# A change to a kernel

A Trainium2 kernel in raw Bass. Each change is traced through the code before it is run; then its result is given, and at the end why.

## The inputs

From the reference program:

~~~python
kernel_name = 'mk_adj_resnorm_d1_adj_512_ba9077'
_drawn_inputs = setup_inputs
def setup_inputs(seed: int = 0):
    np.random.seed(seed)
    _w = jnp.asarray
    def _rec_inputs():
        import jax
        import jax.numpy as jnp
        _gk = jax.random.key(seed)
        x = 7.22e-05 + 1 * jax.random.normal(jax.random.fold_in(_gk, 1), (128, 64, 512), jnp.float32)
        _a = jax.random.bernoulli(jax.random.fold_in(_gk, 2), 0.125, (64, 64))
        _a = jnp.logical_or(_a, jnp.swapaxes(_a, -1, -2))
        _a = jnp.logical_or(_a, jnp.eye(64, dtype=bool))
        adj = _a.astype(jnp.int32)
        return x, adj
    x, adj = _rec_inputs()
    def _L0_gnn_setup():
        import jax, jax.numpy as jnp
        import numpy as np
        LEAKY_ALPHA = 0.01
        NEG_INF = -1000000000.0
        LN_EPS = 1e-05
        def _gat_heads(x, adj, W, a):
            O = W.shape[-1]
            Wh = jnp.einsum('bnf,hfo->bhno', x, W)
            f1 = jnp.einsum('bhno,ho->bhn', Wh, a[:, :O])
            f2 = jnp.einsum('bhno,ho->bhn', Wh, a[:, O:])
            e = f1[:, :, :, None] + f2[:, :, None, :]
            e = jnp.where(e > 0, e, LEAKY_ALPHA * e)
            e = jnp.where(adj[None, None] > 0, e, NEG_INF)
            attn = jax.nn.softmax(e, axis=-1)
            return jnp.einsum('bhnm,bhmo->bhno', attn, Wh)
        key = jax.random.key(seed)
        ks = jax.random.split(key, 10)
        B, N, F_in, F_hid, H, F_out, D_ff = (8, 2048, 512, 512, 4, 512, 512)
        s = 0.05
        return {'enc_inputs': jax.random.normal(ks[0], (B, N, F_in), jnp.float32), 'adj': jax.random.randint(ks[1], (N, N), 0, 2, jnp.int32), 'W_heads': jax.random.normal(ks[2], (H, F_in, F_hid), jnp.float32) * s, 'a_heads': jax.random.normal(ks[3], (H, 2 * F_hid), jnp.float32) * s, 'W_out': jax.random.normal(ks[4], (H * F_hid, F_out), jnp.float32) * s, 'a_out': jax.random.normal(ks[5], (2 * F_out,), jnp.float32) * s, 'w1': jax.random.normal(ks[6], (F_out, D_ff), jnp.float32) * s, 'b1': jnp.zeros((D_ff,), jnp.float32), 'w2': jax.random.normal(ks[7], (D_ff, F_out), jnp.float32) * s, 'b2': jnp.zeros((F_out,), jnp.float32), 'ln_gamma': jnp.ones((F_out,), jnp.float32), 'ln_beta': jnp.zeros((F_out,), jnp.float32)}
    _L0_gnn_all = _L0_gnn_setup()
    _L0_gnn_in = {k: v for k, v in _L0_gnn_all.items() if k in ('W_heads', 'a_heads', 'W_out', 'a_out', 'w1', 'b1', 'w2', 'b2', 'ln_gamma', 'ln_beta', )}
    del _L0_gnn_all
    return {
        "x": x,
        "adj": adj,
        "L0_gnn_W_heads": _L0_gnn_in["W_heads"],
        "L0_gnn_a_heads": _L0_gnn_in["a_heads"],
        "L0_gnn_W_out": _L0_gnn_in["W_out"],
        "L0_gnn_a_out": _L0_gnn_in["a_out"],
        "L0_gnn_w1": _L0_gnn_in["w1"],
        "L0_gnn_b1": _L0_gnn_in["b1"],
        "L0_gnn_w2": _L0_gnn_in["w2"],
        "L0_gnn_b2": _L0_gnn_in["b2"],
        "L0_gnn_ln_gamma": _L0_gnn_in["ln_gamma"],
        "L0_gnn_ln_beta": _L0_gnn_in["ln_beta"],
    }
def setup_inputs(seed=0):
    import zlib
    import numpy as np
    out = dict(_drawn_inputs(seed))
    spreads = {'L0_gnn_b1': (0.0, 0.1),
     'L0_gnn_b2': (0.0, 0.1),
     'L0_gnn_ln_gamma': (1.0, 0.2),
     'L0_gnn_ln_beta': (0.0, 0.1)}
    factors = {}
    for name, (base, spread) in spreads.items():
        noise = np.random.default_rng([zlib.crc32(name.encode()), seed]).standard_normal(out[name].shape)
        drawn = base * np.exp(spread * noise) if base else spread * noise
        out[name] = jnp.asarray(drawn.astype(out[name].dtype))
    for name, factor in factors.items():
        out[name] = (out[name] * factor).astype(out[name].dtype)
    return out
~~~

## The kernel

This version passes the check below. Parts that the changes do not touch are left out, as marked.

~~~python
from contextlib import ExitStack
import numpy as np
def build(nc, x, x_t, adj, w_heads, a_heads, w_out, a_out, w1, b1, w2, b2, gamma, beta, mid, out):
    import concourse.bass as bass
    from concourse import mybir
    F32, F32R = mybir.dt.float32, mybir.dt.float32r
    ALU, ACT = mybir.AluOpType, mybir.ActivationFunctionType
    AX = mybir.AxisListType.X
    P = 128
    N = adj.shape[0]
    NH, F, O = w_heads.shape
    FT = F // P
    OT = O // P
    CB = 4
    CP = CB // 2
    T = CB * N
    CHUNKS = x.shape[0] // T
    TILES = NH * OT
    GQ = FT * CP
    LAG = 3
    RING = LAG + 1
    ALPHA = 0.01
    MASKED, OPEN = -1.0e9, 3.0e38
    DT = w1.shape[1] // P
    EPS = 1e-5
# ... lines 26 to 29 left out
    with ExitStack() as ctx:
        def sb(name, shape, dt=F32):
            return ctx.enter_context(nc.sbuf_tensor(name, shape, dt))
        def sem(name):
            return ctx.enter_context(nc.semaphore(name))
        with nc.sbuf_tensor("wh_raw", [P, NH, FT, O], F32) as wh_raw, \
                nc.sbuf_tensor("wo_raw", [P, TILES, O], F32) as wo_raw:
            pass
        with ExitStack() as feed_forward:
            def sb_ff(name, shape, dt=F32):
                return feed_forward.enter_context(nc.sbuf_tensor(name, shape, dt))
            with nc.sbuf_tensor("w1_raw", [P, FT, DT * P], F32) as w1_raw, \
                    nc.sbuf_tensor("w2_raw", [P, DT, F], F32) as w2_raw:
# ... lines 43 to 61 left out
        attn_t_hi = sb("attn_t_hi", [P, CP, NH, P], F32R)
        attn_t_lo = sb("attn_t_lo", [P, CP, NH, P], F32R)
        wo_hi = sb("wo_hi", [P, TILES, O], F32R)
        u = sb("u", [P, FT, 2 * NH])
        a_row = sb("a_row", [P, 2, O])
        x_dup = sb("x_dup", [P, F])
        attn = sb("attn", [P, CP, NH, 2, N])
        g_hi = sb("g_hi", [P, NH, FT, T], F32R)
        g_lo = sb("g_lo", [P, NH, FT, T], F32R)
        h_full = sb("h_full", [P, 2, T])
        h_hi = sb("h_hi", [P, RING, T], F32R)
        h_lo = sb("h_lo", [P, RING, T], F32R)
        logits = sb("logits", [P, CP, 2 * NH])
        logits2 = sb("logits2", [P, 2, CP])
        attn2 = sb("attn2", [P, CP, N])
        attn2_bd = sb("attn2_bd", [P, CP, P])
        attn2_t_hi = sb("attn2_t_hi", [P, CP, P], F32R)
        attn2_t_lo = sb("attn2_t_lo", [P, CP, P], F32R)
        t_hi = sb("t_hi", [P, O], F32R)
        t_lo = sb("t_lo", [P, O], F32R)
        o_buf = sb("o_buf", [P, O])
        row_max = sb("row_max", [P, CP * NH])
        row_sum = sb("row_sum", [P, CP * NH])
# ... lines 85 to 92 left out
        inv_std = sb("inv_std", [P, 2, CP])
        eps = sb("eps", [P, 1])
        ident = sb("ident", [P, P])
        same_batch = sb("same_batch", [P, P])
        node_ident = sb("node_ident", [P, N])
        with nc.sbuf_tensor("adj_i", [P, N], mybir.dt.int32) as adj_i:
            pass
        limit = sb("limit", [P, N])
        def bank(name):
            return ctx.enter_context(nc.psum_tensor(name, [P, 512], F32))
        t_ps = [[bank(f"t_ps{k}{p}") for p in range(CP)] for k in range(2)]
        h_ps = [bank(f"h_ps{k}") for k in range(2)]
        x_ps = [bank(f"x_ps{k}") for k in range(2)]
# ... lines 106 to 111 left out
        x_in, x_t_in, mid_out = sem("x_in"), sem("x_t_in"), sem("mid_out")
        const_step, const_done, limit_done = sem("const_step"), sem("const_done"), sem("limit_done")
        wh_hi_done, wh_lo_done, u_done = sem("wh_hi_done"), sem("wh_lo_done"), sem("u_done")
        wo_hi_done, wo_lo_done = sem("wo_hi_done"), sem("wo_lo_done")
        x_hi_done, x_lo_done = sem("x_hi_done"), sem("x_lo_done")
        logits_ps, logits_sb = sem("logits_ps"), sem("logits_sb")
        diag_done, spread_ps, scores_done, exps_done = (
            sem("diag_done"), sem("spread_ps"), sem("scores_done"), sem("exps_done"))
        attn_done, attn_t_ps, attn_t_hi_done, attn_t_lo_done = (
            sem("attn_done"), sem("attn_t_ps"), sem("attn_t_hi_done"), sem("attn_t_lo_done"))
        front_step = sem("front_step")
        g_ps, g_hi_done, g_lo_done = sem("g_ps"), sem("g_hi_done"), sem("g_lo_done")
# ... lines 124 to 145 left out
        stats_done, inv_done = [sem(f"stats_done{k}") for k in range(2)], [sem(f"inv_done{k}") for k in range(2)]
        scaled, aggr_turn = sem("scaled"), sem("aggr_turn")
        block = ctx.enter_context(nc.Block())
        attn_flat = attn[:, :, :, :, :].rearrange("p a h d n -> p (a h d n)")
        attn_g = attn[:, :, :, :, :].rearrange("p a h d n -> p (a h) d n")
        scores_g, attn_copy = attn_g[:, :, 0, :], attn_g[:, :, 1, :]
        HALF = TILES // 2
        a_all = wo_raw[:, HALF:HALF + 2 * NH, :]
        HEAD_TILES = NH * FT
        def after(eng, what, count):
            if not isinstance(count, int) or count > 0:
                eng.wait_ge(what, count)
        LAST = CHUNKS - 1
        LAYERS_TILES, LAYERS_PAIRS = CHUNKS * TILES, CHUNKS * CP
        first_of = lambda c: isinstance(c, int) and c == 0
        def chunks(eng, iteration):
            iteration(0, 0, first=True, last=False)
            iteration(1, 1, first=False, last=False)
            with eng.Fori(1, CHUNKS // 2 - 1, 1) as i:
                iteration(i * 2, 0, first=False, last=False)
                iteration(i * 2 + 1, 1, first=False, last=False)
            iteration(CHUNKS - 2, 0, first=False, last=False)
            iteration(CHUNKS - 1, 1, first=False, last=True)
        @block.sync
        def _(sp):
            for half in range(2):
                sp.dma_start(adj_i[half * N:(half + 1) * N, :], adj).then_inc(adj_in, 16)
            def load_wo(k):
                part = slice(k * HALF, (k + 1) * HALF)
                sp.dma_start(wo_raw[:, part, :], w_out.rearrange("(v p) o -> p v o", p=P)[:, part, :])\
                    .then_inc(wo_in[k], 16)
            def load_x(c, b):
                after(sp, x_lo_done, c * CB + b)
                for half in range(2):
                    sp.dma_start(x_dup[half * N:(half + 1) * N, :],
                                 x[bass.ts(c * CB + b, N), :]).then_inc(x_in, 16)
            def load_x_t(c, p):
                if p == 0:
                    after(sp, attn_t_ps, c * CP)
                sp.dma_start(attn_flat[:, p * F:(p + 1) * F], x_t[bass.ts(c * CP + p, P), :])\
                    .then_inc(x_t_in, 16)
            def front(c):
                for p in range(CP):
                    load_x_t(c, p)
                for b in range(CB):
                    load_x(c, b)
            def tail(c):
                for p in range(CP):
                    sp.wait_ge(o_elu, c * CP + p + 1)
                    sp.dma_start(mid[bass.ts(c * CP + p, P), :], o_buf[:, :]).then_inc(mid_out, 16)
            def iteration(c, par, first, last):
                if not last:
                    front(c + 1)
                if last:
                    sp.wait_ge(g_ps, CHUNKS * GQ)
                    load_o(0, 0)
                    load_o(1, 1)
                    sp.wait_ge(h_ps_done, LAST * TILES + 2 * OT)
                    sp.dma_start(w1_raw[:, :, :], w1.rearrange("(a p) d -> p a d", p=P)).then_inc(w_in, 16)
                    sp.dma_start(w2_raw[:, :, :], w2.rearrange("(a p) f -> p a f", p=P)).then_inc(w_in, 16)
                if not first:
                    tail(c - 1)
            def load_o(c, par):
                after(sp, ot_ps_done, (c - 1) * CP)
                after(sp, ob_done, (c - 1) * CP)
                sp.wait_ge(mid_out, (c + 1) * CP * 16)
                sp.dma_start(o_in[:, par, :, :], mid_v[:, bass.ds(c * CP, CP), :]).then_inc(o_load[par], 16)
            def load_x_again(c, par):
                after(sp, xb_done, (c - 1) * CP)
                sp.dma_start(x_again[:, par, :, :], x_v[:, bass.ds(c * CP, CP), :]).then_inc(x_load[par], 16)
            def save(c):
                for p in range(CP):
                    sp.wait_ge(res_done, c * CP + p + 1)
                    sp.dma_start(out[bass.ts(c * CP + p, P), :], res[:, p, :]).then_inc(store[p], 16)
            def ff_iteration(c, par, first, last):
                if not last and not first:
                    load_o(c + 1, 1 - par)
                    load_x_again(c + 1, 1 - par)
                if isinstance(c, int) and c == 1:
                    tail(LAST)
                if not first:
                    save(c - 1)
            for p in range(CP):
                load_x_t(0, p)
            load_x(0, 0)
            for h in range(NH):
                sp.dma_start(a_all[:, 2 * h:2 * h + 2, :].rearrange("p k o -> p (k o)"),
                             a_heads[h:h + 1, :].partition_broadcast(P)).then_inc(a_heads_in[h], 16)
                sp.dma_start(wh_raw[:, h, :, :], w_heads[h].rearrange("(a p) o -> p a o", p=P))\
                    .then_inc(wh_in[h], 16)
                if h > 0:
                    load_x(0, h)
            load_wo(0)
            sp.dma_start(a_row[:, :, :].rearrange("p a o -> p (a o)"),
                         a_out[0:1, :].partition_broadcast(P)).then_inc(a_row_in, 16)
            sp.dma_start(b1_col[:, :], b1).then_inc(row_in, 16)
            sp.wait_ge(u_done, 2 * HEAD_TILES)
            load_wo(1)
            chunks(sp, iteration)
# ... lines 245 to 253 left out
        @block.tensor
        def _(pe):
            mm, transpose = nc.tensor.matmul, nc.tensor.transpose
            def logits_of(c):
                pe.wait_ge(x_t_in, (c + 1) * CP * 16)
                after(pe, g_lo_done, c * GQ - 1)
                for p in range(CP):
                    for ft in range(FT):
                        last = mm(x_ps[0][:, p * 2 * NH:(p + 1) * 2 * NH],
                                  attn_flat[:, p * F + ft * P:p * F + (ft + 1) * P], u[:, ft, :],
                                  start=ft == 0, stop=ft == FT - 1)
                last.then_inc(logits_ps, 1)
            def spread(c):
                pe.wait_ge(diag_done, c + 1)
                mm(x_ps[0][:, :], same_batch[:, :], scores_g, start=True, stop=True).then_inc(spread_ps, 1)
            def transpose_attn(c, p):
                if p == 0:
                    pe.wait_ge(attn_done, c + 1)
                else:
                    pe.wait_ge(attn_t_lo_done, c * CP + p)
                for h in range(NH):
                    twice = attn[:, p, h, :, :].rearrange("p d n -> p (d n)")
                    last = transpose(x_ps[0][:, h * P:(h + 1) * P], twice, ident[:, :])
                last.then_inc(attn_t_ps, 1)
# ... lines 278 to 322 left out
            def spread2(c, in_loop):
                pe.wait_ge(diag2_done, c + 1)
                if in_loop:
                    pe.wait_ge(g_lo_done, (c + 2) * GQ)
                else:
                    after(pe, o_elu, c * CP)
                mm(x_ps[1][:, 0:P], same_batch[:, :], attn2[:, :, :], start=True, stop=True)\
                    .then_inc(spread2_ps, 1)
            def transpose_attn2(c):
                pe.wait_ge(attn2_done, c + 1)
                for p in range(CP):
                    last = transpose(x_ps[1][:, p * P:(p + 1) * P], attn2_bd[:, p, :], ident[:, :])
                last.then_inc(attn2_t_ps, 1)
            def attend2(c, p):
                pe.wait_ge(t_lo_done, c * CP + p + 1)
                if p == 0:
                    pe.wait_ge(attn2_t_lo_done, c + 1)
                else:
                    pe.wait_ge(o_elu, c * CP + p)
                to = x_ps[1][:, :]
                mm(to, attn2_t_hi[:, p, :], t_hi[:, :], start=True, stop=False)
                mm(to, attn2_t_hi[:, p, :], t_lo[:, :], start=False, stop=False)
                mm(to, attn2_t_lo[:, p, :], t_hi[:, :], start=False, stop=True).then_inc(o_ps, 1)
            def iteration(c, par, first, last):
# ... lines 347 to 353 left out
                for v in range(TILES):
                    if first and v % OT == 0:
                        pe.wait_ge(wh_lo_done, FT * (v // OT + 1))
                    head(c, v)
                    if v >= LAG:
# ... lines 359 to 366 left out
                        if v == 14:
                            attend2(c - 1, 1)
                    if not last:
                        if v == 1:
                            logits_of(c + 1)
                        if v == 6:
                            spread(c + 1)
# ... lines 374 to 377 left out
            def transpose_o(c, par, turn, p):
                if p == 0:
                    pe.wait_ge(o_load[par], turn * 16)
                after(pe, ot_lo_done, c * CP + p)
                for ft in range(FT):
                    last = transpose(ot_ps[:, ft * P:(ft + 1) * P], o_in[:, par, p, ft * P:(ft + 1) * P],
                                     ident[:, :])
                last.then_inc(ot_ps_done, 1)
            def hidden(c, dt):
                if dt == 0:
                    pe.wait_ge(ot_lo_done, (c + 1) * CP)
                after(pe, hid_done, c * DT + dt - 1)
                to = hid_ps[dt % 2][:, 0:T]
                for ft in range(FT):
                    a, b = (w[:, ft, dt * P:(dt + 1) * P] for w in (w1_hi, w1_lo))
                    mm(to, a, ot_hi[:, ft, :], start=ft == 0, stop=False)
                    mm(to, a, ot_lo[:, ft, :], start=False, stop=False)
                    end = mm(to, b, ot_hi[:, ft, :], start=False, stop=ft == FT - 1)
                end.then_inc(hid_ps_done, 1)
            def result(c, p):
                after(pe, y_done, (c - 1) * CP + p + 1)
                if first_of(c):
                    pe.wait_ge(t_lo_done, LAST * CP)
                for dt in range(DT):
                    if p == 0:
                        pe.wait_ge(hid_lo_done, c * DT + dt + 1)
                    a, b = (s[:, dt, p * P:(p + 1) * P] for s in (hid_hi, hid_lo))
                    to = y_ps[p][:, :]
                    mm(to, a, w2_hi[:, dt, :], start=dt == 0, stop=False)
                    mm(to, a, w2_lo[:, dt, :], start=False, stop=False)
                    end = mm(to, b, w2_hi[:, dt, :], start=False, stop=dt == DT - 1)
                end.then_inc(y_ps_done, 1)
# ... lines 410 to 422 left out
                    if not last:
                        transpose_o(c + 1, 1 - par, next_turn, p)
                    result(c, p)
            pe.wait_ge(u_done, 2 * HEAD_TILES)
            pe.wait_ge(const_done, 1)
            logits_of(0)
            spread(0)
            transpose_attn(0, 0)
            transpose_attn(0, 1)
# ... lines 432 to 446 left out
        def _(act):
            copy, exp = ACT.Copy, ACT.Exp
            def g_round(c, q):
                ft, p = q // CP, q % CP
                if q == 0:
                    after(act, h_ps_done, c * TILES)
                act.wait_ge(g_ps, c * GQ + q + 1)
                to = g_hi[:, :, ft, p * P:(p + 1) * P].rearrange("p h (b n) -> p b h n", b=2)
                act.activation(to, g_banks[q % 4][:, :].rearrange("p (b h n) -> p b h n", b=2, h=NH), copy)\
                    .then_inc(g_hi_done, 1)
            def x_round(c, b):
                act.wait_ge(x_in, (c * CB + b + 1) * 32)
                if b == 0:
                    after(act, g_ps, c * GQ)
                act.activation(x_split[:, b, :], x_dup[:, :], copy).then_inc(x_hi_done, 1)
            def exps(c):
                act.wait_ge(scores_done, c + 1)
                act.activation(scores_g, scores_g, exp).then_inc(exps_done, 1)
            def attn_t_round(c, p):
                act.wait_ge(attn_t_ps, c * CP + p + 1)
                after(act, g_ps, c * GQ)
                act.activation(attn_t_hi[:, p, :, :].rearrange("p h n -> p (h n)"), x_ps[0][:, :], copy)\
                    .then_inc(attn_t_hi_done, 1)
            def exps2(c):
                act.wait_ge(scores2_done, c + 1)
                act.activation(attn2[:, :, :], attn2[:, :, :], exp).then_inc(exps2_done, 1)
            def attn2_t_round(c):
                act.wait_ge(attn2_t_ps, c + 1)
                after(act, o_ps, c * CP)
                act.activation(attn2_t_hi[:, :, :].rearrange("p a n -> p (a n)"), x_ps[1][:, 0:CP * P], copy)\
                    .then_inc(attn2_t_hi_done, 1)
            def t_round(c, par, p):
                if p == 0:
                    act.wait_ge(t_done, (c + 1) * TILES)
                after(act, o_ps, c * CP + p)
                act.activation(t_hi[:, :], t_ps[par][p][:, :], copy).then_inc(t_hi_done, 1)
            def out_exp(c, p):
                act.wait_ge(o_ps, c * CP + p + 1)
                act.wait_ge(logits2_done, c + 1)
                after(act, mid_out, (c * CP + p) * 16)
                act.activation(o_buf[:, :], x_ps[1][:, :], exp).then_inc(o_exp, 1)
            def iteration(c, par, first, last):
                for q in range(GQ):
                    g_round(c, q)
                for v in range(TILES):
# ... lines 492 to 505 left out
                        if v == 15:
                            out_exp(c - 1, 1)
                    if not last:
                        if v in (1, 4, 7, 10):
                            x_round(c + 1, v // 3)
                        if v == 8:
                            exps(c + 1)
# ... lines 513 to 519 left out
                    after(act, t_done, c * TILES + v - LAG)
                    act.activation(h_hi[:, v % RING, :], h_full[:, v % 2, :], copy).then_inc(h_hi_done, 1)
            def weights_round(ft):
                act.wait_ge(w_in, 32)
                act.activation(w1_hi[:, ft, :], w1_raw[:, ft, :], copy).then_inc(w_hi_done, 1)
                act.activation(w2_hi[:, ft, :], w2_raw[:, ft, :], copy).then_inc(w_hi_done, 1)
            def ot_round(c, p):
                act.wait_ge(ot_ps_done, c * CP + p + 1)
                after(act, hid_ps_done, c * DT)
                act.activation(ot_hi[:, :, p * P:(p + 1) * P],
                               ot_ps[:, :].rearrange("p (f n) -> p f n", f=FT), copy).then_inc(ot_hi_done, 1)
            def deviation(c, k, ready, done):
                act.wait_ge(ready, (c + 1) * CP)
                act.activation(std[:, k, :], moments[:, k, :, 1], ACT.Sqrt, bias=eps[:, :]).then_inc(done, 1)
# ... lines 534 to 563 left out
            def wo_round(k):
                act.wait_ge(wo_in[k // HALF], 16)
                act.activation(wo_hi[:, k, :], wo_raw[:, k, :], copy).then_inc(wo_hi_done, 1)
            for h in range(NH):
                x_round(0, h)
                act.wait_ge(wh_in[h], 16)
                for ft in range(FT):
                    act.activation(wh_hi[:, h, ft, :], wh_raw[:, h, ft, :], copy).then_inc(wh_hi_done, 1)
            exps(0)
            attn_t_round(0, 0)
            attn_t_round(0, 1)
            chunks(act, iteration)
# ... lines 576 to 583 left out
        def _(dve):
            tt, ts, stt = nc.vector.tensor_tensor, nc.vector.tensor_scalar, nc.vector.scalar_tensor_tensor
            def logits_out(c):
                dve.wait_ge(logits_ps, c + 1)
                after(dve, diag_done, c)
                nc.vector.tensor_copy(logits[:, :, :].rearrange("p a k -> p (a k)"),
                                      x_ps[0][:, 0:CP * 2 * NH]).then_inc(logits_sb, 1)
            def scores(c):
                dve.wait_ge(spread_ps, c + 1)
                dve.wait_ge(logits_sb, c + 1)
                spread_view = x_ps[0][:, :].rearrange("p (a h n) -> p a h n", a=CP, h=NH)
                f1 = logits[:, :, 0:NH].unsqueeze(3).to_broadcast([P, CP, NH, N])
                sc, base = scores_g, c * 6
                tt(attn[:, :, :, 0, :], spread_view, f1, ALU.add).then_inc(front_step, 1)
                dve.wait_ge(front_step, base + 1)
                stt(sc, sc, ALPHA, sc, ALU.mult, ALU.max).then_inc(front_step, 1)
                dve.wait_ge(front_step, base + 2)
                tt(sc, sc, limit[:, :].unsqueeze(1).to_broadcast([P, CP * NH, N]), ALU.min)\
                    .then_inc(front_step, 1)
                dve.wait_ge(front_step, base + 3)
                nc.vector.tensor_reduce(row_max[:, :], sc, AX, ALU.max).then_inc(front_step, 1)
                dve.wait_ge(front_step, base + 4)
                tt(sc, sc, row_max[:, :].unsqueeze(2).to_broadcast([P, CP * NH, N]), ALU.subtract)\
                    .then_inc(scores_done, 1)
            def normalise(c):
                base = c * 6 + 4
                dve.wait_ge(exps_done, c + 1)
                nc.vector.tensor_reduce(row_sum[:, :], scores_g, AX, ALU.add).then_inc(front_step, 1)
                dve.wait_ge(front_step, base + 1)
                nc.vector.reciprocal(row_inv[:, :], row_sum[:, :]).then_inc(front_step, 1)
                dve.wait_ge(front_step, base + 2)
                inv = row_inv[:, :].unsqueeze(2).to_broadcast([P, CP * NH, N])
                tt(attn_copy, scores_g, inv, ALU.mult)
                tt(scores_g, scores_g, inv, ALU.mult).then_inc(attn_done, 1)
            def attn_t_rest(c, p):
                dve.wait_ge(attn_t_hi_done, c * CP + p + 1)
                hi, lo = (s[:, p, :, :].rearrange("p h n -> p (h n)") for s in (attn_t_hi, attn_t_lo))
                tt(lo, x_ps[0][:, :], hi.bitcast(F32), ALU.subtract).then_inc(attn_t_lo_done, 1)
            def g_rest(c, q):
                ft, p = q // CP, q % CP
                dve.wait_ge(g_hi_done, c * GQ + q + 1)
                hi, lo = (s[:, :, ft, p * P:(p + 1) * P].rearrange("p h (b n) -> p b h n", b=2)
                          for s in (g_hi, g_lo))
                tt(lo, g_banks[q % 4][:, :].rearrange("p (b h n) -> p b h n", b=2, h=NH), hi.bitcast(F32),
                   ALU.subtract).then_inc(g_lo_done, 1)
# ... lines 629 to 659 left out
            def normalise2(c):
                base = c * (2 * CP - 1 + 6) + 2 * CP - 1 + 4
                dve.wait_ge(exps2_done, c + 1)
                nc.vector.tensor_reduce(row_sum2[:, :], attn2[:, :, :], AX, ALU.add).then_inc(tail_step, 1)
                dve.wait_ge(tail_step, base + 1)
                nc.vector.reciprocal(row_inv2[:, :], row_sum2[:, :]).then_inc(tail_step, 1)
                dve.wait_ge(tail_step, base + 2)
                for half in range(2):
                    rows = slice(half * N, (half + 1) * N)
                    last = tt(attn2_bd[rows, :, half * N:(half + 1) * N], attn2[rows, :, :],
                              row_inv2[rows, :].unsqueeze(2).to_broadcast([N, CP, N]), ALU.mult)
                last.then_inc(attn2_done, 1)
            def attn2_t_rest(c):
                dve.wait_ge(attn2_t_hi_done, c + 1)
                hi, lo = (s[:, :, :].rearrange("p a n -> p (a n)") for s in (attn2_t_hi, attn2_t_lo))
                tt(lo, x_ps[1][:, 0:CP * P], hi.bitcast(F32), ALU.subtract).then_inc(attn2_t_lo_done, 1)
            def t_rest(c, par, p):
                dve.wait_ge(t_hi_done, c * CP + p + 1)
                tt(t_lo[:, :], t_ps[par][p][:, :], t_hi[:, :].bitcast(F32), ALU.subtract)\
                    .then_inc(t_lo_done, 1)
            def out_elu(c, p):
                dve.wait_ge(o_exp, c * CP + p + 1)
                ts(o_buf[:, :], o_buf[:, :], 1.0, -1.0, ALU.min, ALU.add).then_inc(o_min, 1)
                dve.wait_ge(o_min, c * CP + p + 1)
                tt(o_buf[:, :], x_ps[1][:, :], o_buf[:, :], ALU.max).then_inc(o_elu, 1)
            def iteration(c, par, first, last):
                for q in range(GQ):
                    g_rest(c, q)
                for v in range(TILES):
# ... lines 689 to 710 left out
                        if v == 15:
                            out_elu(c - 1, 1)
                    if not last:
                        if v == 2:
                            logits_out(c + 1)
                        if v == 7:
                            scores(c + 1)
# ... lines 718 to 725 left out
            def weights_rest(ft):
                for k, (raw, hi, lo) in enumerate(((w1_raw, w1_hi, w1_lo), (w2_raw, w2_hi, w2_lo))):
                    dve.wait_ge(w_hi_done, 2 * ft + k + 1)
                    tt(lo[:, ft, :], raw[:, ft, :], hi[:, ft, :].bitcast(F32), ALU.subtract).then_inc(w_lo_done, 1)
            def ot_rest(c, p):
                dve.wait_ge(ot_hi_done, c * CP + p + 1)
                hi, lo = (s[:, :, p * P:(p + 1) * P] for s in (ot_hi, ot_lo))
                tt(lo, ot_ps[:, :].rearrange("p (f n) -> p f n", f=FT), hi.bitcast(F32), ALU.subtract)\
                    .then_inc(ot_lo_done, 1)
            def moments_of(c, k, source, step, ready):
                for p in range(CP):
                    dve.wait_ge(step, c * CP + p + 1)
                    nc.vector.bn_stats(stats[:, k, p, :], source[:, p, :]).then_inc(stats_done[k], 1)
                dve.wait_ge(stats_done[k], (c + 1) * CP)
                dve.sem_inc(aggr_turn, 1)
                for p in range(CP):
                    nc.vector.bn_aggr(moments[:, k, p, :], stats[:, k, p, :]).then_inc(ready, 1)
            def inverse(c, k, done):
                dve.wait_ge(done, c + 1)
                nc.vector.reciprocal(inv_std[:, k, :], std[:, k, :]).then_inc(inv_done[k], 1)
                dve.wait_ge(inv_done[k], c + 1)
            def norms(c, rest1, rest2):
# ... lines 748 to 773 left out
                for p in range(CP):
                    after(dve, store[p], c * 16)
                    dve.wait_ge(mean2_done, c * CP + p + 1)
                    ts(res[:, p, :], z[:, p, :], moments[:, 1, p, 0:1], inv_std[:, 1, p:p + 1],
                       ALU.subtract, ALU.mult).then_inc(res_done, 1)
            def ff_iteration(c, par, first, last):
                if first:
                    scores2(LAST)
                    normalise2(LAST)
                    ot_rest(1, 0)
                    attn2_t_rest(LAST)
                    t_rest(LAST, LAST % 2, 0)
                else:
                    norms(c - 1, True, not last)
            dve.wait_ge(adj_in, 32)
            ts(limit[:, :], adj_i[:, :], 0.0, OPEN, ALU.is_gt, ALU.mult).then_inc(limit_done, 1)
            dve.wait_ge(limit_done, 1)
            ts(limit[:, :], limit[:, :], MASKED, None, ALU.add).then_inc(limit_done, 1)
            dve.wait_ge(limit_done, 2)
            nc.vector.memset(attn2_bd[:, :, :], 0.0)
            for i in range(HEAD_TILES):
                h, ft = i // FT, i % FT
                dve.wait_ge(wh_in[h], 16)
                dve.wait_ge(a_heads_in[h], 16)
                for j in range(2):
                    after(dve, u_done, 2 * i + j - 1)
                    nc.vector.tensor_tensor_reduce(
                        out=h_ps[j][:, :], in0=wh_raw[:, h, ft, :], in1=a_all[:, 2 * h + j, :], scale=1.0, scalar=0.0,
                        op0=ALU.mult, op1=ALU.add, accum_out=u[:, ft, j * NH + h:j * NH + h + 1])\
                        .then_inc(u_done, 1)
            logits_out(0)
            scores(0)
            normalise(0)
            attn_t_rest(0, 0)
            attn_t_rest(0, 1)
            nc.vector.memset(eps[:, :], EPS).then_inc(eps_done, 1)
            chunks(dve, iteration)
            for p in range(CP):
# ... lines 812 to 818 left out
        def _(pool):
            tt = nc.gpsimd.tensor_tensor
            def x_rest(c, b):
                n = c * CB + b
                pool.wait_ge(x_hi_done, n + 1)
                rest = x_split[N:P, b, :]
                tt(rest, x_dup[N:P, :], rest.bitcast(F32), ALU.subtract).then_inc(x_lo_done, 1)
                pool.wait_ge(x_lo_done, n + 1)
            def diagonal(c):
                pool.wait_ge(logits_sb, c + 1)
                pool.wait_ge(logits_ps, c + 1)
                tt(attn[:, :, :, 0, :], logits[:, :, NH:2 * NH].unsqueeze(3).to_broadcast([P, CP, NH, N]),
                   node_ident[:, :].unsqueeze(1).unsqueeze(1).to_broadcast([P, CP, NH, N]), ALU.mult)\
                    .then_inc(diag_done, 1)
            def diagonal2(c):
                pool.wait_ge(logits2_done, c + 1)
                after(pool, attn2_done, c)
                tt(attn2[:, :, :], logits2[:, 1, :].unsqueeze(2).to_broadcast([P, CP, N]),
                   node_ident[:, :].unsqueeze(1).to_broadcast([P, CP, N]), ALU.mult).then_inc(diag2_done, 1)
            def iteration(c, par, first, last):
                for v in range(TILES):
                    pool.wait_ge(h_hi_done, c * TILES + v + 1)
                    tt(h_lo[:, v % RING, :], h_full[:, v % 2, :], h_hi[:, v % RING, :].bitcast(F32),
                       ALU.subtract).then_inc(h_lo_done, 1)
                    if v == 1 and not first:
                        diagonal2(c - 1)
                    if not last:
                        if v in (2, 5, 8, 11):
                            pool.wait_ge(h_lo_done, c * TILES + v + 1)
                            x_rest(c + 1, v // 3)
                        if v == 3:
                            diagonal(c + 1)
            def sums(c, par, turn):
                for p in range(CP):
                    n = c * CP + p
                    pool.wait_ge(o_load[par], turn * 16)
                    after(pool, y_done, n - CP + 1)
                    tt(ob[:, p, :], o_in[:, par, p, :], b2_row[:, :], ALU.add).then_inc(ob_done, 1)
                    pool.wait_ge(x_load[par], turn * 16)
                    after(pool, z_done, n - CP + 1)
                    tt(xb[:, p, :], x_again[:, par, p, :], beta_row[:, :], ALU.add).then_inc(xb_done, 1)
            def ff_iteration(c, par, turn):
                for dt in range(DT):
                    pool.wait_ge(hid_hi_done, c * DT + dt + 1)
                    after(pool, y_ps_done, c * CP)
                    tt(hid_lo[:, dt, :], hid[:, dt % 2, :], hid_hi[:, dt, :].bitcast(F32), ALU.subtract)\
                        .then_inc(hid_lo_done, 1)
                    if first_of(c) and dt == 0:
                        diagonal2(LAST)
                sums(c, par, turn)
            nc.gpsimd.memset(same_batch[:, :], 0.0).then_inc(const_step, 1)
            nc.gpsimd.memset(ident[:, :], 0.0).then_inc(const_step, 1)
            pool.wait_ge(const_step, 2)
            nc.gpsimd.memset(same_batch[0:N, 0:N], 1.0).then_inc(const_step, 1)
            pool.wait_ge(const_step, 3)
            nc.gpsimd.memset(same_batch[N:P, N:P], 1.0).then_inc(const_step, 1)
            pool.wait_ge(const_step, 4)
            nc.gpsimd.affine_select(out=ident[:, :], in_=ident[:, :], compare_op=ALU.not_equal, fill=1.0,
                                    base=0, pattern=[[-1, P]], channel_multiplier=1)\
                .then_inc(const_step, 1)
            pool.wait_ge(const_step, 5)
            tt(node_ident[:, :], ident[:, 0:N], ident[:, N:P], ALU.add).then_inc(const_done, 1)
            pool.wait_ge(const_done, 1)
            for i in range(HEAD_TILES):
                h, ft = i // FT, i % FT
                if ft == 0:
                    after(pool, wh_lo_done, i)
                    x_rest(0, h)
                if i == HEAD_TILES - FT:
                    diagonal(0)
                pool.wait_ge(wh_hi_done, i + 1)
                pool.wait_ge(u_done, 2 * (i + 1))
                tt(wh_lo[:, h, ft, :], wh_raw[:, h, ft, :], wh_hi[:, h, ft, :].bitcast(F32), ALU.subtract)\
                    .then_inc(wh_lo_done, 1)
            chunks(pool, iteration)
            pool.wait_ge(t_done, LAYERS_TILES)
            pool.wait_ge(row_in, 64)
            ff_iteration(0, 0, 1)
            ff_iteration(1, 1, 1)
# ... lines 898 to 902 left out
_INS = ["x", "x_t", "adj", "w_heads", "a_heads", "w_out", "a_out", "w1", "b1", "w2", "b2", "gamma", "beta"]
def kernel(**inputs):
# ... lines 905 to 919 left out
    args = [nc.dram_tensor(f"in_{k}", arrays[f"in_{k}"].shape, mybir.dt.from_np(arrays[f"in_{k}"].dtype),
                           kind="ExternalInput").ap() for k in _INS]
    mid = nc.dram_tensor("mid", x.shape, mybir.dt.float32, kind="Internal").ap()
    out = nc.dram_tensor("out", x.shape, mybir.dt.float32, kind="ExternalOutput").ap()
# ... lines 924 to 927 left out
~~~

## The check

Each version is built for the chip and then run in the instruction-level simulator with its race detector on. The run must end, and the outputs must be finite and agree with the reference within bounds. A version can fail by a data race, a semaphore race, a deadlock, NaN or inf, wrong values, a read of memory that it has not written, or a refusal by the build. The simulator fills memory that was never written with NaN and refuses most reads of bytes that still belong to an earlier tile.

## Change 1, to the kernel above

~~~diff
--- before.py
+++ after.py
@@ -62,9 +62,11 @@
         attn_t_hi = sb("attn_t_hi", [P, CP, NH, P], F32R)
         attn_t_lo = sb("attn_t_lo", [P, CP, NH, P], F32R)
         wo_hi = sb("wo_hi", [P, TILES, O], F32R)
-        u = sb("u", [P, FT, 2 * NH])
+        u_split = sb("u_split", [P, FT, 2, 2 * NH], F32R)
         a_row = sb("a_row", [P, 2, O])
         x_dup = sb("x_dup", [P, F])
+        with nc.sbuf_tensor("diag", [P, 2, CP, NH, N], F32R) as diag:
+            pass
         attn = sb("attn", [P, CP, NH, 2, N])
         g_hi = sb("g_hi", [P, NH, FT, T], F32R)
         g_lo = sb("g_lo", [P, NH, FT, T], F32R)
@@ -74,6 +76,7 @@
         logits = sb("logits", [P, CP, 2 * NH])
         logits2 = sb("logits2", [P, 2, CP])
         attn2 = sb("attn2", [P, CP, N])
+        u = attn2[:, :, :].rearrange("p a n -> p (a n)")[:, 0:FT * 2 * NH].rearrange("p (f k) -> p f k", f=FT)
         attn2_bd = sb("attn2_bd", [P, CP, P])
         attn2_t_hi = sb("attn2_t_hi", [P, CP, P], F32R)
         attn2_t_lo = sb("attn2_t_lo", [P, CP, P], F32R)
@@ -93,7 +96,8 @@
         inv_std = sb("inv_std", [P, 2, CP])
         eps = sb("eps", [P, 1])
         ident = sb("ident", [P, P])
-        same_batch = sb("same_batch", [P, P])
+        fold = sb("fold", [4 * NH, 2 * NH])
+        same_batch = sb("same_batch", [P, P], F32R)
         node_ident = sb("node_ident", [P, N])
         with nc.sbuf_tensor("adj_i", [P, N], mybir.dt.int32) as adj_i:
             pass
@@ -112,8 +116,11 @@
         x_in, x_t_in, mid_out = sem("x_in"), sem("x_t_in"), sem("mid_out")
         const_step, const_done, limit_done = sem("const_step"), sem("const_done"), sem("limit_done")
         wh_hi_done, wh_lo_done, u_done = sem("wh_hi_done"), sem("wh_lo_done"), sem("u_done")
+        u_hi_done, u_lo_done = sem("u_hi_done"), sem("u_lo_done")
         wo_hi_done, wo_lo_done = sem("wo_hi_done"), sem("wo_lo_done")
         x_hi_done, x_lo_done = sem("x_hi_done"), sem("x_lo_done")
+        x_t_hi_done, x_t_lo_done, logits_t_ps, logits_t_sb, f2_step = (
+            sem("x_t_hi_done"), sem("x_t_lo_done"), sem("logits_t_ps"), sem("logits_t_sb"), sem("f2_step"))
         logits_ps, logits_sb = sem("logits_ps"), sem("logits_sb")
         diag_done, spread_ps, scores_done, exps_done = (
             sem("diag_done"), sem("spread_ps"), sem("scores_done"), sem("exps_done"))
@@ -146,6 +153,8 @@
         stats_done, inv_done = [sem(f"stats_done{k}") for k in range(2)], [sem(f"inv_done{k}") for k in range(2)]
         scaled, aggr_turn = sem("scaled"), sem("aggr_turn")
         block = ctx.enter_context(nc.Block())
+        f2_hi, f2_lo = (s[:, :].rearrange("p (a h) -> p a h", a=CP) for s in (row_max, row_sum))
+        folded = attn[:, :, :, :, :].rearrange("p a h d n -> p (a h d n)")[0:4 * NH, 0:T]
         attn_flat = attn[:, :, :, :, :].rearrange("p a h d n -> p (a h d n)")
         attn_g = attn[:, :, :, :, :].rearrange("p a h d n -> p (a h) d n")
         scores_g, attn_copy = attn_g[:, :, 0, :], attn_g[:, :, 1, :]
@@ -225,16 +234,15 @@
                     tail(LAST)
                 if not first:
                     save(c - 1)
-            for p in range(CP):
-                load_x_t(0, p)
-            load_x(0, 0)
             for h in range(NH):
                 sp.dma_start(a_all[:, 2 * h:2 * h + 2, :].rearrange("p k o -> p (k o)"),
                              a_heads[h:h + 1, :].partition_broadcast(P)).then_inc(a_heads_in[h], 16)
                 sp.dma_start(wh_raw[:, h, :, :], w_heads[h].rearrange("(a p) o -> p a o", p=P))\
                     .then_inc(wh_in[h], 16)
-                if h > 0:
-                    load_x(0, h)
+                if h == 0:
+                    for p in range(CP):
+                        load_x_t(0, p)
+                load_x(0, h)
             load_wo(0)
             sp.dma_start(a_row[:, :, :].rearrange("p a o -> p (a o)"),
                          a_out[0:1, :].partition_broadcast(P)).then_inc(a_row_in, 16)
@@ -254,18 +262,27 @@
         @block.tensor
         def _(pe):
             mm, transpose = nc.tensor.matmul, nc.tensor.transpose
+            def logits_t_of(c):
+                pe.wait_ge(x_t_lo_done, (c + 1) * CP)
+                after(pe, g_lo_done, c * GQ - 1)
+                for ft in range(FT):
+                    both = u_split[:, ft, :, :].rearrange("p s k -> p (s k)")
+                    mm(x_ps[0][0:4 * NH, T:2 * T], both, attn_t_hi[:, :, ft, :], start=ft == 0, stop=False)
+                    last = mm(x_ps[0][0:2 * NH, T:2 * T], u_split[:, ft, 0, :], attn_t_lo[:, :, ft, :],
+                              start=False, stop=ft == FT - 1)
+                last.then_inc(logits_t_ps, 1)
             def logits_of(c):
-                pe.wait_ge(x_t_in, (c + 1) * CP * 16)
-                after(pe, g_lo_done, c * GQ - 1)
-                for p in range(CP):
-                    for ft in range(FT):
-                        last = mm(x_ps[0][:, p * 2 * NH:(p + 1) * 2 * NH],
-                                  attn_flat[:, p * F + ft * P:p * F + (ft + 1) * P], u[:, ft, :],
-                                  start=ft == 0, stop=ft == FT - 1)
+                pe.wait_ge(logits_t_sb, c + 1)
+                for p in range(CP):
+                    last = mm(x_ps[0][:, p * 2 * NH:(p + 1) * 2 * NH], folded[:, p * P:(p + 1) * P], fold[:, :],
+                              start=True, stop=True)
                 last.then_inc(logits_ps, 1)
             def spread(c):
-                pe.wait_ge(diag_done, c + 1)
-                mm(x_ps[0][:, :], same_batch[:, :], scores_g, start=True, stop=True).then_inc(spread_ps, 1)
+                pe.wait_ge(diag_done, (c + 1) * 2)
+                for k in range(2):
+                    last = mm(x_ps[0][:, :], same_batch[:, :], diag[:, k, :, :, :].rearrange("p a h n -> p (a h n)"),
+                              start=k == 0, stop=k == 1)
+                last.then_inc(spread_ps, 1)
             def transpose_attn(c, p):
                 if p == 0:
                     pe.wait_ge(attn_done, c + 1)
@@ -326,7 +343,7 @@
                     pe.wait_ge(g_lo_done, (c + 2) * GQ)
                 else:
                     after(pe, o_elu, c * CP)
-                mm(x_ps[1][:, 0:P], same_batch[:, :], attn2[:, :, :], start=True, stop=True)\
+                mm(x_ps[1][:, 0:P], same_batch[:, :].bitcast(F32), attn2[:, :, :], start=True, stop=True)\
                     .then_inc(spread2_ps, 1)
             def transpose_attn2(c):
                 pe.wait_ge(attn2_done, c + 1)
@@ -367,7 +384,9 @@
                         if v == 14:
                             attend2(c - 1, 1)
                     if not last:
-                        if v == 1:
+                        if v == 3:
+                            logits_t_of(c + 1)
+                        if v == 4:
                             logits_of(c + 1)
                         if v == 6:
                             spread(c + 1)
@@ -423,8 +442,9 @@
                     if not last:
                         transpose_o(c + 1, 1 - par, next_turn, p)
                     result(c, p)
-            pe.wait_ge(u_done, 2 * HEAD_TILES)
+            pe.wait_ge(u_lo_done, 1)
             pe.wait_ge(const_done, 1)
+            logits_t_of(0)
             logits_of(0)
             spread(0)
             transpose_attn(0, 0)
@@ -459,6 +479,15 @@
                 if b == 0:
                     after(act, g_ps, c * GQ)
                 act.activation(x_split[:, b, :], x_dup[:, :], copy).then_inc(x_hi_done, 1)
+            def x_t_round(c):
+                after(act, g_ps, c * GQ)
+                act.wait_ge(x_t_in, (c + 1) * CP * 16)
+                for p in range(CP):
+                    act.activation(attn_t_hi[:, p, :, :].rearrange("p h n -> p (h n)"),
+                                   attn_flat[:, p * F:(p + 1) * F], copy).then_inc(x_t_hi_done, 1)
+            def logits_t_out(c):
+                act.wait_ge(logits_t_ps, c + 1)
+                act.activation(folded, x_ps[0][0:4 * NH, T:2 * T], copy).then_inc(logits_t_sb, 1)
             def exps(c):
                 act.wait_ge(scores_done, c + 1)
                 act.activation(scores_g, scores_g, exp).then_inc(exps_done, 1)
@@ -506,6 +535,10 @@
                         if v == 15:
                             out_exp(c - 1, 1)
                     if not last:
+                        if v == 0:
+                            x_t_round(c + 1)
+                        if v == 3:
+                            logits_t_out(c + 1)
                         if v in (1, 4, 7, 10):
                             x_round(c + 1, v // 3)
                         if v == 8:
@@ -565,10 +598,13 @@
                 act.wait_ge(wo_in[k // HALF], 16)
                 act.activation(wo_hi[:, k, :], wo_raw[:, k, :], copy).then_inc(wo_hi_done, 1)
             for h in range(NH):
-                x_round(0, h)
                 act.wait_ge(wh_in[h], 16)
                 for ft in range(FT):
                     act.activation(wh_hi[:, h, ft, :], wh_raw[:, h, ft, :], copy).then_inc(wh_hi_done, 1)
+                if h == 0:
+                    x_t_round(0)
+                x_round(0, h)
+            logits_t_out(0)
             exps(0)
             attn_t_round(0, 0)
             attn_t_round(0, 1)
@@ -585,9 +621,14 @@
             tt, ts, stt = nc.vector.tensor_tensor, nc.vector.tensor_scalar, nc.vector.scalar_tensor_tensor
             def logits_out(c):
                 dve.wait_ge(logits_ps, c + 1)
-                after(dve, diag_done, c)
+                after(dve, diag_done, c * 2)
                 nc.vector.tensor_copy(logits[:, :, :].rearrange("p a k -> p (a k)"),
-                                      x_ps[0][:, 0:CP * 2 * NH]).then_inc(logits_sb, 1)
+                                      x_ps[0][:, 0:CP * 2 * NH]).then_inc(f2_step, 1)
+                f2 = logits[:, :, NH:2 * NH]
+                dve.wait_ge(f2_step, c * 2 + 1)
+                nc.vector.tensor_copy(f2_hi.bitcast(F32R), f2).then_inc(f2_step, 1)
+                dve.wait_ge(f2_step, c * 2 + 2)
+                tt(f2_lo, f2, f2_hi, ALU.subtract).then_inc(logits_sb, 1)
             def scores(c):
                 dve.wait_ge(spread_ps, c + 1)
                 dve.wait_ge(logits_sb, c + 1)
@@ -711,7 +752,7 @@
                         if v == 15:
                             out_elu(c - 1, 1)
                     if not last:
-                        if v == 2:
+                        if v == 4:
                             logits_out(c + 1)
                         if v == 7:
                             scores(c + 1)
@@ -790,6 +831,7 @@
             dve.wait_ge(limit_done, 1)
             ts(limit[:, :], limit[:, :], MASKED, None, ALU.add).then_inc(limit_done, 1)
             dve.wait_ge(limit_done, 2)
+            dve.wait_ge(const_done, 1)
             nc.vector.memset(attn2_bd[:, :, :], 0.0)
             for i in range(HEAD_TILES):
                 h, ft = i // FT, i % FT
@@ -801,6 +843,10 @@
                         out=h_ps[j][:, :], in0=wh_raw[:, h, ft, :], in1=a_all[:, 2 * h + j, :], scale=1.0, scalar=0.0,
                         op0=ALU.mult, op1=ALU.add, accum_out=u[:, ft, j * NH + h:j * NH + h + 1])\
                         .then_inc(u_done, 1)
+            dve.wait_ge(u_done, 2 * HEAD_TILES)
+            nc.vector.tensor_copy(u_split[:, :, 0, :], u).then_inc(u_hi_done, 1)
+            dve.wait_ge(u_hi_done, 1)
+            tt(u_split[:, :, 1, :], u, u_split[:, :, 0, :].bitcast(F32), ALU.subtract).then_inc(u_lo_done, 1)
             logits_out(0)
             scores(0)
             normalise(0)
@@ -826,10 +872,14 @@
                 pool.wait_ge(x_lo_done, n + 1)
             def diagonal(c):
                 pool.wait_ge(logits_sb, c + 1)
-                pool.wait_ge(logits_ps, c + 1)
-                tt(attn[:, :, :, 0, :], logits[:, :, NH:2 * NH].unsqueeze(3).to_broadcast([P, CP, NH, N]),
-                   node_ident[:, :].unsqueeze(1).unsqueeze(1).to_broadcast([P, CP, NH, N]), ALU.mult)\
-                    .then_inc(diag_done, 1)
+                for k, part in enumerate((f2_hi, f2_lo)):
+                    tt(diag[:, k, :, :, :], part.unsqueeze(3).to_broadcast([P, CP, NH, N]),
+                       node_ident[:, :].unsqueeze(1).unsqueeze(1).to_broadcast([P, CP, NH, N]), ALU.mult)\
+                        .then_inc(diag_done, 1)
+            def x_t_rest(c, p):
+                pool.wait_ge(x_t_hi_done, c * CP + p + 1)
+                hi, lo = (s[:, p, :, :].rearrange("p h n -> p (h n)") for s in (attn_t_hi, attn_t_lo))
+                tt(lo, attn_flat[:, p * F:(p + 1) * F], hi.bitcast(F32), ALU.subtract).then_inc(x_t_lo_done, 1)
             def diagonal2(c):
                 pool.wait_ge(logits2_done, c + 1)
                 after(pool, attn2_done, c)
@@ -846,7 +896,9 @@
                         if v in (2, 5, 8, 11):
                             pool.wait_ge(h_lo_done, c * TILES + v + 1)
                             x_rest(c + 1, v // 3)
-                        if v == 3:
+                        if v < CP:
+                            x_t_rest(c + 1, v)
+                        if v == 4:
                             diagonal(c + 1)
             def sums(c, par, turn):
                 for p in range(CP):
@@ -866,30 +918,39 @@
                     if first_of(c) and dt == 0:
                         diagonal2(LAST)
                 sums(c, par, turn)
-            nc.gpsimd.memset(same_batch[:, :], 0.0).then_inc(const_step, 1)
+            in_batch = attn2_bd[:, 0, :]
+            nc.gpsimd.memset(in_batch, 0.0).then_inc(const_step, 1)
             nc.gpsimd.memset(ident[:, :], 0.0).then_inc(const_step, 1)
             pool.wait_ge(const_step, 2)
-            nc.gpsimd.memset(same_batch[0:N, 0:N], 1.0).then_inc(const_step, 1)
+            nc.gpsimd.memset(in_batch[0:N, 0:N], 1.0).then_inc(const_step, 1)
             pool.wait_ge(const_step, 3)
-            nc.gpsimd.memset(same_batch[N:P, N:P], 1.0).then_inc(const_step, 1)
+            nc.gpsimd.memset(in_batch[N:P, N:P], 1.0).then_inc(const_step, 1)
             pool.wait_ge(const_step, 4)
+            tt(same_batch[:, :], in_batch, in_batch, ALU.mult).then_inc(const_step, 1)
             nc.gpsimd.affine_select(out=ident[:, :], in_=ident[:, :], compare_op=ALU.not_equal, fill=1.0,
                                     base=0, pattern=[[-1, P]], channel_multiplier=1)\
                 .then_inc(const_step, 1)
-            pool.wait_ge(const_step, 5)
-            tt(node_ident[:, :], ident[:, 0:N], ident[:, N:P], ALU.add).then_inc(const_done, 1)
+            pool.wait_ge(const_step, 6)
+            tt(node_ident[:, :], ident[:, 0:N], ident[:, N:P], ALU.add).then_inc(const_step, 1)
+            pool.wait_ge(const_step, 7)
+            tt(fold[:, :], ident[0:4 * NH, 0:2 * NH], ident[0:4 * NH, 2 * NH:4 * NH], ALU.add)\
+                .then_inc(const_done, 1)
             pool.wait_ge(const_done, 1)
             for i in range(HEAD_TILES):
                 h, ft = i // FT, i % FT
-                if ft == 0:
-                    after(pool, wh_lo_done, i)
-                    x_rest(0, h)
-                if i == HEAD_TILES - FT:
-                    diagonal(0)
                 pool.wait_ge(wh_hi_done, i + 1)
                 pool.wait_ge(u_done, 2 * (i + 1))
                 tt(wh_lo[:, h, ft, :], wh_raw[:, h, ft, :], wh_hi[:, h, ft, :].bitcast(F32), ALU.subtract)\
                     .then_inc(wh_lo_done, 1)
+                if i == FT - 1:
+                    for p in range(CP):
+                        x_t_rest(0, p)
+                    pool.wait_ge(x_t_lo_done, CP)
+                if ft == FT - 1:
+                    pool.wait_ge(wh_lo_done, i + 1)
+                    x_rest(0, h)
+                if i == HEAD_TILES - FT - 1:
+                    diagonal(0)
             chunks(pool, iteration)
             pool.wait_ge(t_done, LAYERS_TILES)
             pool.wait_ge(row_in, 64)
~~~

### Trace

1. The hunks in order.
- `u` gives way to `u_split` [P,4,2,8] F32R. `diag` [P,2,2,4,64] F32R is opened and closed just before `attn`.
- `u` becomes a view of the first 32 floats of `attn2`.
- `fold` [16,8] is new; `same_batch` becomes F32R.
- Seven semaphores are added.
- `f2_hi`/`f2_lo` view `row_max`/`row_sum`; `folded` views `attn` [0:16, 0:256].
- SP start loads: `a_heads`/`wh` come first, x_t follows head 0's weights, and each `load_x` follows its `wh`.
- PE: `logits_t_of`, a new `logits_of`, a two-pass `spread`; `same_batch` bitcast in `spread2`; positions v=3 and v=4.
- ACT: `x_t_round` (v=0), `logits_t_out` (v=3), new start order.
- DVE: `logits_out` in three instructions at v=4; a `const_done` wait; the u split.
- Pool: `x_t_rest`, two-part `diagonal` at v=4, constants via `in_batch` in `attn2_bd`, start loop reordered.

2. Sizes: T=256, CHUNKS=32, TILES=16, GQ=8, NH=FT=4. Per partition, `diag` is 1024 floats and `attn` is 2·4·2·64=1024, so both occupy the same 4 KiB. Net growth is 128 B for `u_split` over `u` plus 32 B for `fold`. No total can be formed from the printed lines, and the growth is small.

3. One chunk's life of that 4 KiB, as five tenants.
- DMA x_t: `after(sp, attn_t_ps, c * CP)` follows the last transposes reading `attn`.
- ACT reads after `x_t_in`; Pool reads after `x_t_hi_done`.
- ACT writes `folded` after `logits_t_ps`, which PE posts only after `x_t_lo_done >= (c+1)*2`, so both Pool reads are over.
- PE reads `folded` after `logits_t_sb`. Pool writes `diag` after `logits_sb`. The deleted `pool.wait_ge(logits_ps, c + 1)` is the suspicious loss: does `diag` overwrite `folded` under PE? DVE's first `logits_out` instruction waits `logits_ps`, and `logits_sb` sits on its third, chained by `f2_step` 2c+1 and 2c+2. The order is carried over.
- PE reads `diag` after `diag_done >= 2(c+1)`; DVE writes scores after `spread_ps`, and `attn_copy` later. Every handover is waited.

4. `attn_t_hi`/`attn_t_lo` now hold x_t halves too. For chunk c+1, ACT waits `g_ps >= (c+1)*8`, all gathers of chunk c, before writing hi; Pool writes lo after that. Then `attn_t_round(c+1)` overwrites hi: its `attn_t_ps` comes from PE transposes later than the logits matmuls, and ACT itself has waited `logits_t_ps`. The DVE write of lo follows `attn_t_hi_done`. No hazard remains there. The body of gather is left out, but its completion is what `g_ps` reports in the printed rounds.

5. Bank `x_ps[0]`. `logits_t_of` waits `g_lo_done >= 8(c+1)-1`, as the old `logits_of` did. It writes columns 256:512 of partitions 0:16. ACT reads, then PE writes columns 0:16 after `logits_t_sb`; DVE reads after `logits_ps`; PE writes the whole bank after `diag_done`, which follows `logits_sb`. No two engines touch the bank together.
   The accumulation: the ft=0 matmul starts over 16 rows, the next adds on rows 0:8 without start. The Trainium skill puts the written bits on quadrant × column, so these rows add onto what the first matmul wrote. Rows 8:16 see no matmul with `stop=True`; the skill says that on hardware `last_mm` has no observable effect and a synchronised read mid-group is allowed, but not how the simulator judges such a read. The later `start=True` in `logits_of` clears bits for the bank, but the folded data has been copied out already.

6. Values. Rows 0:8 hold u_hi·x_hi+u_hi·x_lo, rows 8:16 hold u_lo·x_hi. `fold` is ident[0:16,0:8]+ident[0:16,8:16], which sums row j and row j+8. Column order: `attn_t_hi[:, :, ft, :]` holds p then node, matching `folded[:, p * P:(p + 1) * P]`. `diag` is (a h n), matching `spread_view`. `f2_hi` is written through an F32R bitcast, so the difference in `f2_lo` is the rounding rest. Dropped terms are second order.

7. Reuse of `row_max`/`row_sum`. Pool reads them in `diagonal`; DVE's reduce into `row_max` comes after `spread_ps`, hence after both `diag_done` increments. The next `logits_out` follows the subtract (through `exps_done`) and the reciprocal (`front_step`). `u` in `attn2`: last read ends at `u_lo_done`, which PE waits before any layer work, and `attn2` is next written by `diagonal2(0)` after `logits2_done`. This is ordered.

8. Constants. Increments 1, 2, 3, 4, then the product 5, affine_select 6, `node_ident` 7, and `fold` posts `const_done`. Waits 2, 3, 4, 6, 7 match. `in_batch` is read by the product before 6, and DVE's memset of `attn2_bd` waits `const_done`. `same_batch` and `diag` are F32R outputs of Pool `tt`, a form `wh_lo` already suggests; `spread2` pairs F32 with F32.

9. Start-up: can it lock? Pool i=0..3 needs `wh_in[0]`, `u_done` 8. `x_t_rest(0,p)` needs ACT `x_t_round(0)` after head 0, whose x_t loads are queued behind `wh[0]`. `x_rest(0,0)` gives `x_lo_done` 1 for `load_x(0,1)`; likewise i=7 for `load_x(0,2)`, i=11 for `load_x(0,3)`. Pool then stops in `diagonal(0)`, still at i=11, for `logits_sb`. DVE needs u for all heads: `wh[3]` is queued before `load_x(0,3)`, and DVE waits for no Pool step but `const_done`. PE needs `u_lo_done`, `x_t_lo_done` 2. ACT reaches `logits_t_out(0)` after `x_round(0,3)`, whose data needs `x_lo_done` 3, posted before `diagonal(0)`. The chain completes.
   One concern is whether `attn_t_hi` lies over `wh_raw`, as `x_t_round(0)` runs before Pool finishes with it. The buffers placed first after that region are in left-out lines, so no overlap can be asserted from print.

10. Steady state. ACT v=0 needs the x_t DMA; SP issues it after `tail(c-2)`, which depends on DVE v=15 of the previous trip. ACT v=3 waits PE v=3, which needs head 3, aggregation of tile 0 and Pool v=1; Pool v=1 needs `h_hi` tile 1. None needs ACT's tile 3. PE v=4 needs ACT v=3; DVE v=4 needs PE v=4, whose head has been issued; Pool v=4 then serves PE v=6 and DVE v=7. Pool v=1 also contains `diagonal2(c-1)`, needing `logits2_done`; the place of `logits2_of` within the trip is left out. If it came after DVE v=4 a cycle would close, but the print does not show that. Last trip: all new calls sit under `if not last`, so c+1 never reaches 32.

11. Operands: K=16 and M=16 or 8 start at partition 0, moving width is 256 or 512, and the PSUM pieces stay in one bank. Semaphore thresholds count one engine's increments each.

12. No fault follows from the printed lines. The riskiest access is Pool's `diag` write over `folded` without the old wait; `dve.wait_ge(logits_ps, c + 1)` ahead of `logits_sb` closes it. Left-out placement and trip order, plus the narrow F32R matmuls, hold the remaining doubt. The forecast is a pass.

Verdict before the run: it passes the check (chance of passing: 75 in 100).

### Result

The version passed the check.

## Why change 1 passed

A near version failed with a semaphore race:

~~~text
SemaphoreRace: Activation (I-3727) waits for semaphore $113 x_t_in >= 16, which can be met by SP (I-56) (incremented it to 16) and also by SP (I-57) (incremented it to 32): on hardware the wait may pass after either.
~~~

From that version to this one:

~~~diff
--- before.py
+++ after.py
@@ -482,6 +482,6 @@
             def x_t_round(c):
                 after(act, g_ps, c * GQ)
-                for p in range(CP):
-                    act.wait_ge(x_t_in, (c * CP + p + 1) * 16)
+                act.wait_ge(x_t_in, (c + 1) * CP * 16)
+                for p in range(CP):
                     act.activation(attn_t_hi[:, p, :, :].rearrange("p h n -> p (h n)"),
                                    attn_flat[:, p * F:(p + 1) * F], copy).then_inc(x_t_hi_done, 1)
~~~

The change makes two engines consume x_t, and it easily breaks at the wait in `x_t_round`. SP issues both loads of a chunk, `load_x_t(c, 0)` and `load_x_t(c, 1)`, with nothing between them, and both increment `x_t_in` by 16. The near version waited `(c * CP + p + 1) * 16`, so chunk 0's first wait was for 16. Its run reports that `x_t_in >= 16` "can be met by SP (I-56)" and "also by SP (I-57)": two loads in flight share one semaphore, so 16 does not say that the first half has landed.

The passing lines wait once, `act.wait_ge(x_t_in, (c + 1) * CP * 16)`: 32 for chunk 0, 64 for chunk 1. Only both full loads reach that. The next chunk's loads cannot add to the count early, because `load_x_t` at p == 0 waits `attn_t_ps` for `c * CP`, which PE posts after work that depends on this x_t. The Trainium skill's DMA page states the rule: with two DMAs on one semaphore, a partial count can be filled by the later one's early completions.

The other tight place, `diag` over `folded`, holds because `logits_sb` follows `dve.wait_ge(logits_ps, c + 1)`.

On a chip. No chip run of this version is shown, and a pass in the simulator leaves that open.

The trace in hindsight. The forecast was right. Step 3 decided the shared 4 KiB correctly, but passed the deciding wait with only "ACT reads after `x_t_in`"; the threshold 32 against two unordered loads was never examined. Step 11's "Semaphore thresholds count one engine's increments each" does not cover that: both loads come from SP, and a partial threshold would still race.

Step 11 is false in "moving width is 256 or 512": the new `logits_of` moves `fold[:, :]`, which is 2 * NH = 8 columns wide. Nothing in the verdict rested on that width.

Steps 9 and 10 left `wh_raw` overlap and the place of `logits2_of` open on left-out lines; the pass settles both for the simulator. It also settles the build's acceptance of the F32R operands.

To carry over. When a change moves the consumer of several DMAs that share one semaphore, check that each wait asks for the total of all loads that may be in flight, not a part of it, unless the loads left out are ordered after the wait or after the increments that it counts.
